# A change to a kernel

A Trainium2 kernel in raw Bass. Each change is traced through the code before it is run; then its result is given, and at the end why.

## The inputs

From the reference program:

~~~python
kernel_name = 'mk_decoder_preln_d1_seqx_r8_6490e1'
~~~

The reference program's inputs, by name, type and shape:

~~~text
x: float32 [16, 128, 256]
ctx_512: float32 [16, 128, 64]
L0_attn_Wr: float32 [256, 256]
L0_attn_br: float32 [256]
L0_attn_Wk: float32 [256, 256]
L0_attn_bk: float32 [256]
L0_attn_Wv: float32 [256, 256]
L0_attn_bv: float32 [256]
L0_attn_Wg: float32 [256, 256]
L0_attn_bg: float32 [256]
L0_attn_Wo: float32 [256, 256]
L0_attn_bo: float32 [256]
L0_attn_ln_g: float32 [256]
L0_attn_ln_b: float32 [256]
L0_attn_maa_k: float32 [256]
L0_attn_maa_v: float32 [256]
L0_attn_maa_r: float32 [256]
L0_attn_maa_g: float32 [256]
L0_attn_time_decay: float32 [32]
L0_attn_time_faaaa: float32 [32]
L0_xattn_Wq: float32 [256, 256]
L0_xattn_Wkv_expand: float32 [512, 64]
L0_xattn_Wout: float32 [256, 256]
L0_ffn_router_w: float32 [8, 256]
L0_ffn_w_gate: float32 [8, 256, 176]
L0_ffn_w_up: float32 [8, 256, 176]
L0_ffn_w_down: float32 [8, 176, 256]
L0_ffn_sw_gate: float32 [256, 704]
L0_ffn_sw_up: float32 [256, 704]
L0_ffn_sw_down: float32 [704, 256]
L0_ffn_shared_gate_w: float32 [256]
~~~

## The kernel

This version passes the check below. Parts that the changes do not touch are left out, as marked.

~~~python
from contextlib import ExitStack
import concourse.bass as bass
from concourse import mybir
F32 = mybir.dt.float32
F32R = mybir.dt.float32r
BF16 = mybir.dt.bfloat16
I32 = mybir.dt.int32
ALU = mybir.AluOpType
ACT = mybir.ActivationFunctionType
AX = mybir.AxisListType.X
P = 128
NEG = -1.0e30
def decoder_layer(nc, x, ctx_in, Wr, br, Wk, bk, Wv, bv, Wg, bg, Wo, bo, ln_g, ln_b,
                  maa_k, maa_v, maa_r, maa_g, time_decay, time_faaaa, Wq, Wkv, Wout,
                  router_w, w_gate, w_up, w_down, sw_gate, sw_up, sw_down, shared_gate_w, out):
    B, T, C = x.shape
    H = time_decay.shape[0]
# ... lines 18 to 21 left out
    E, _, I = w_gate.shape
    SI = sw_gate.shape[1]
    KC = C // P
    GB = 4
    NG = B // GB
    GT = GB * T
    HT = GT // 2
    NR = E * I
    NF = NR + SI
    FB = -(-NF // P)
    FP = FB * P
    FN = 2 * FB
# ... lines 34 to 38 left out
    with es:
# ... lines 40 to 45 left out
        def sem(name):
            return es.enter_context(nc.semaphore(name))
# ... lines 48 to 53 left out
        wGh = sb("wGh", [P, KC, FP], F32R)
        wUh = sb("wUh", [P, KC, FP], F32R)
        wGl, rawG = sb_with_view("wGl", "rawG", [P, KC, FP])
        wUl, rawU = sb_with_view("wUl", "rawU", [P, KC, FP])
        wDl, rawD = sb_with_view("wDl", "rawD", [P, FB, C])
        wDh, rawS = sb_with_view("wDh", "rawS", [P, FB, C])
# ... lines 60 to 74 left out
        xTf, pexB = sb_with_view("xTf", "pexB", [P, 2, KC, GT])
        hT = sb("hT", [P, 2, 2, HT], F32R)
        res = sb("res", [P, 2, GB, C], F32)
        hb = sb("hb", [P, 2, HT], F32)
        CWS = 3
        cwb = sb("cwb", [P, CWS, HT], F32)
        st = sb("st", [P, 2, GB, 6], F32)
        mv = sb("mv", [P, 2, GB, 2], F32)
        ve = sb("ve", [P, 2, GB], F32)
        rstd = sb("rstd", [P, 2, GB], F32)
        nm = sb("nm", [P, XH], F32)
        nm2 = sb("nm2", [P, 4, 2, XH], BF16)
        nmT = sb("nmT", [P, P], BF16)
# ... lines 88 to 94 stand in the diff
        XX = A[:, 2048:3072].rearrange("p (k b t) -> p k b t", k=KC, b=GB)
        vt = tokx
        gact = A[:, 3072:4096].rearrange("p (k n) -> p k n", k=KC)
        VW = 4 * N
        vpad = A[:, 4096:5120].rearrange("p (s n) -> p s n", s=2)
        rbd = A[:, 5120:6144].rearrange("p (s j t) -> p s j t", s=2, j=4)
        R2 = 6144
        xnT = A[:, R2:R2 + KC * GB * (T + 1)].rearrange("p (k b t) -> p k b t", k=KC, b=GB)
        xm = A[:, R2 + 1032:R2 + 3080].rearrange("p (s n) -> p s n", s=4)
        cwT = A[0:E + 1, R2 + 3080:R2 + 3080 + GT]
        att = A[:, R2:R2 + 4096].rearrange("p (s n) -> p s n", s=8)
# ... lines 106 to 131 left out
        tok2 = A[:, 5120:6144].rearrange("p (b c) -> p b c", b=GB)
        S = sb("S", [P, 400], F32)
# ... lines 134 to 153 left out
        cwD = nc.dram_tensor("cw_rows", (NG, E + 1, GT), F32, kind="Internal").ap()
        PSB = es.enter_context(nc.psum_tensor("bank", [P, 8, 512], F32))
        PS = [PSB[:, i, :] for i in range(8)]
# ... lines 157 to 244 left out
        xTf_hi = sem("xTf_hi")
# ... lines 246 to 249 left out
        r_step = sem("r_step")
        r_exp = sem("r_exp")
        cw_ready = sem("cw_ready")
        cw_turned = sem("cw_turned")
# ... lines 254 to 260 stand in the diff
        h_scaled = sem("h_scaled")
        h_hi = sem("h_hi")
        h_lo = sem("h_lo")
        down_done = sem("down_done")
        x3_ready = sem("x3_ready")
        out_done = sem("out_done")
        R_EXP = 14
        R_STEPS = 20
# ... lines 269 to 278 left out
        W_BANK = [0, 1, 5, 6, 7, 0, 1, 6, 7]
# ... lines 280 to 288 left out
        FW = [(wGh, wGl, rawG, 0, FP), (wGh, wGl, rawG, 1, FP), (wUh, wUl, rawU, 0, NU), (wUh, wUl, rawU, 1, NU)]
        FD = [(0, 6), (6, RB), (RB, RB + SB)]
        NFW = len(FW) + len(FD) + 1
        def split_part(n, pool_side):
            if n < 4:
                hi, lo, raw, k, width = FW[n]
# ... lines 295 to 303 left out
        def packed(n):
            return n % FB == FB - 1
        def hidden(n):
            return slice(0, P // 2) if packed(n) else slice(0, P)
        def up_part(bank, n):
            return bank[P // 2:P, 0:HT] if packed(n) else bank[:, HT:GT]
        def split_hi(n):
            if n < 4:
                hi, lo, raw, k, width = FW[n]
                return hi[:, k, 0:width], raw[:, k, 0:width]
            if n < 7:
                j0, j1 = FD[n - 4]
                return wDh[:, j0:j1, :], rawD[:, j0:j1, :]
            return wDh[0:64, FB - 1, :], rawD[0:64, FB - 1, :]
        def expert_rows(j):
            cuts = sorted({j * P, min((j + 1) * P, NF)} | {n * I for n in range(1, E + 1) if j * P < n * I < (j + 1) * P})
            return [(a - j * P, b - j * P, min(a // I, E)) for a, b in zip(cuts, cuts[1:])]
        def cw_bank(g):
            return 6 if g + 1 < NG else 1
        CW_DMAS = [len(expert_rows(n % FB)) for n in range(FN)]
# ... lines 324 to 338 stand in the diff
            for p, k in (("a", 2), ("b", 1), ("c", 2)):
                COUNT[f"x{b}{p}"] = k
        assert sum(COUNT.values()) == TICKS
        def ticks_at(g, point):
            first = sum(COUNT[p] for p in POINTS[:POINTS.index(point)])
            return range(first, first + COUNT[point])
        SPLIT_AT_END = dict(act=("y0",) + tuple(f"x{b}b" for b in range(GB)), pool=("n2", "y0") + tuple(f"x{b}b" for b in range(GB)))
        def split_late(engine, g, n):
            return 1 <= n <= FN and not any(n - 1 == ticks_at(g, p)[-1] for p in SPLIT_AT_END[engine])
        HIGH_AT = dict(n1=(3, 4), n2=(5, 6, 7))
        LOW_AT = dict(n5=(1, 2, 3), x0a=(0, 4, 5), r2=(6, 7))
        LOW_POOL_AT = dict(n5=(3,), x1c=(4,), x3c=(5, 6))
        @block.sync
        def _(sp):
            sp.dma_start(tokx, x[0:GB].rearrange("b t c -> t b c")).then_inc(x_in, 16)
            sp.dma_start(td, time_decay.partition_broadcast(P)).then_inc(decay_in, 16)
            sp.dma_start(bvB[:], bv.partition_broadcast(P)).then_inc(bias_in, 16)
            for n, v in ((MR, maa_r), (MK, maa_k), (MV, maa_v), (MG, maa_g), (BR, br), (BK, bk), (BG, bg)):
                with nc.allow_non_contiguous_dma(reason="256 values"):
                    sp.dma_start(cols[:, n, :], v.rearrange("(k p) -> p k", p=P)).then_inc(row_in, 16)
            sp.dma_start(tf, time_faaaa.partition_broadcast(P)).then_inc(row_in, 16)
            for d in range(2):
                sp.dma_start(kv_raw[:, :, d, :], Wkv.rearrange("(o p) l -> p o l", p=P)).then_inc(w_in[W_KV], 16)
            sp.wait_ge(rw_zero, 1)
            sp.dma_start(rw_raw[0:E, :], router_w).then_inc(w_in[W_RT], 16)
            sp.dma_start(rw_raw[E:E + 1, :], shared_gate_w.unsqueeze(0)).then_inc(w_in[W_RT], 16)
            for n, v in ((LNG, ln_g), (LNB, ln_b)):
                with nc.allow_non_contiguous_dma(reason="256 values"):
                    sp.dma_start(cols[:, n, :], v.rearrange("(k p) -> p k", p=P)).then_inc(edge_in, 16)
            sp.dma_start(boB[:], bo.partition_broadcast(P)).then_inc(edge_in, 16)
            for n in range(W_EARLY):
                sp.wait_ge(w_in[n], 16)
            for w, (raw, we, ws) in enumerate(((rawG, w_gate, sw_gate), (rawU, w_up, sw_up))):
                for k in range(KC):
                    ks = slice(k * P, (k + 1) * P)
                    sp.dma_start(raw[:, k, 0:NR].rearrange("p (e i) -> p e i", e=E), we[:, ks, :].rearrange("e p i -> p e i")).then_inc(f_in[2 * w + k], 16)
                    if w == 0:
                        sp.dma_start(raw[:, k, NR:NF], ws[ks, :]).then_inc(f_in[k], 16)
                        sp.dma_start(raw[:, k, NF:FP], sw_up[ks, NU - NR:SI]).then_inc(f_in[k], 16)
                    else:
                        sp.dma_start(raw[:, k, NR:NU], ws[ks, 0:NU - NR]).then_inc(f_in[2 + k], 16)
            for n, ((j0, j1), src) in enumerate(zip(FD, (wd, wd, sw_down))):
                s0 = (j0 - (RB if j0 >= RB else 0)) * P
                sp.dma_start(rawD[:, j0:j1, :], src[s0:s0 + (j1 - j0) * P, :].rearrange("(j p) c -> p j c", p=P)).then_inc(f_in[4 + n], 16)
            sp.dma_start(rawD[0:64, FB - 1, :], sw_down[SB * P:SI, :]).then_inc(f_in[7], 16)
            def ffn_tick(f, n):
                c = f * FN + n
                if n < FN:
                    if c >= CWS:
                        sp.wait_ge(h_scaled, c - CWS + 1)
                    for a, b, e in expert_rows(n % FB):
                        hs = slice((n // FB) * HT, (n // FB + 1) * HT)
                        sp.dma_start(cwb[a:b, c % CWS, :], cwD[f, e, hs].partition_broadcast(b - a)).then_inc(cwb_in[c % CWS], 16)
                for half, when in ((0, FB + 8), (1, TICKS - 1)):
                    if n == when:
                        sp.wait_ge(x3_ready, f * 2 + half + 1)
                        bs = slice(f * GB + 2 * half, f * GB + 2 * half + 2)
                        sp.dma_start(out[bs].rearrange("b t c -> t b c"), res[:, f % 2, 2 * half:2 * half + 2, :]).then_inc(out_done, 16)
            def point(g, name):
                if g:
                    for n in ticks_at(g, name):
                        ffn_tick(g - 1, n)
            for g in range(NG):
                sp.wait_ge(ctx_turned, g)
                sp.dma_start(cx[:], ctx_in[g * GB:(g + 1) * GB].rearrange("b t c -> t b c")).then_inc(ctx_arrived, 16)
                if g >= 2:
                    sp.wait_ge(out_done, 32 * (g - 1))
                sp.dma_start(res[:, g % 2], x[g * GB:(g + 1) * GB].rearrange("b t c -> t b c")).then_inc(xres_in, 16)
                for name in ("n0", "n1", "n2", "n3", "n4", "n5"):
                    point(g, name)
                if g + 1 < NG:
                    sp.wait_ge(vpad_ready, g * 8 + 8)
                    sp.wait_ge(y_part, g * 8 + 8)
                    sp.dma_start(tokx, x[(g + 1) * GB:(g + 2) * GB].rearrange("b t c -> t b c")).then_inc(x_in, 16)
                for b in range(GB):
                    for p in "abc":
                        point(g, f"x{b}{p}")
                point(g, "y0")
                for name in ("r0", "r1", "r2", "r3"):
                    point(g, name)
# ... lines 419 to 435 stand in the diff
            done = [0]
            def made(ins):
                done[0] += 1
                ins.then_inc(consts, 1)
# ... lines 440 to 477 left out
            def receptance(g, u):
# ... lines 479 to 487 left out
                pool.tensor_tensor(rbd[:, u % 2, :, :], rT[:, m, b * T:(b + 1) * T].unsqueeze(1).to_broadcast([P, 4, T]),
                                   mcol[:].unsqueeze(2).to_broadcast([P, 4, T]), ALU.mult).then_inc(rbd_ready, 1)
# ... lines 490 to 500 left out
            def decay_cut_half(n):
                hs = slice(n * H // 2, (n + 1) * H // 2)
# ... lines 503 to 505 left out
            def diagonal(n):
                hs = slice(H // 2 + n * H // 4, H // 2 + (n + 1) * H // 4)
# ... lines 508 to 514 left out
            def low_part(f, n):
                c = f * FN + n
                pool.wait_ge(h_hi, c + 1)
                hr = hidden(n)
                pool.tensor_tensor(hT[hr, c % 2, 1, :], hb[hr, c % 2, :], hT[hr, c % 2, 0, :].bitcast(F32),
                                   ALU.subtract).then_inc(h_lo, 1)
            def ffn_tick(f, n):
                if split_late("pool", f + 1, n):
                    low_part(f, n - 1)
                if n < FN:
                    c = f * FN + n
                    pool.wait_ge(gu_used, c + 1)
                    pool.wait_ge(cwb_in[c % CWS], cwb_landed(f, n))
                    hr = hidden(n)
                    pool.tensor_tensor(hb[hr, c % 2, :], hb[hr, c % 2, :], cwb[hr, c % CWS, :], ALU.mult).then_inc(h_scaled, 1)
            def split_low(n):
                pool.wait_ge(f_hi, n + 1)
                hi, lo, raw = split_part(n, True)
                pool.tensor_tensor(lo, raw, hi.bitcast(F32), ALU.subtract).then_inc(f_lo[1], 1)
            def point(g, name):
                if g:
                    for n in ticks_at(g, name):
                        ffn_tick(g - 1, n)
                    if name in SPLIT_AT_END["pool"]:
                        low_part(g - 1, n)
                else:
                    for n in LOW_POOL_AT.get(name, ()):
                        if name == "n5":
                            pool.wait_ge(xn_ready[1], GB)
                        split_low(n)
            for g in range(NG):
# ... lines 546 to 556 left out
                pool.tensor_tensor(res[:, g % 2], res[:, g % 2], boB[:].unsqueeze(1).to_broadcast([P, GB, C]), ALU.add).then_inc(xbo_ready, 1)
# ... lines 558 to 570 left out
                for b in range(GB):
                    point(g, f"x{b}a")
                    point(g, f"x{b}b")
                    for i in range(4):
                        pool.wait_ge(p_exp, g * 16 + 4 * b + i + 1)
                        e3 = weights_of(g, b)[:, i, :].rearrange("p (h t) -> p h t", h=4)
                        pool.affine_select(out=e3, in_=e3, compare_op=ALU.is_ge, fill=0.0, base=0,
                                           pattern=[[0, 4], [1, T]], channel_multiplier=-1).then_inc(p_ready, 1)
# ... lines 579 to 582 left out
                    point(g, f"x{b}c")
                point(g, "y0")
                layer_rstd(2, g)
                for name in ("r0", "r1", "r2", "r3"):
                    point(g, name)
# ... lines 588 to 608 stand in the diff
                act.dma_start(sq_raw[n], src.rearrange("(o p) i -> p o i", p=P)).then_inc(w_in[n], 16)
            act.wait_ge(decay_in, 16)
            act.activation(td, td, ACT.Exp).then_inc(td_exp, 1)
            def take_weight(n, dst):
                act.wait_ge(w_tp, n + 1)
                act.activation(dst, PS[W_BANK[n]][:, :].rearrange("p (i o) -> p i o", i=KC), ACT.Copy).then_inc(w_taken, 1)
# ... lines 615 to 617 left out
            def mixed_input(g):
                act.wait_ge(xn_turned[0], g * 4 + 4)
                act.wait_ge(edge_zero, g + 1)
                act.activation(xnT[:, 0, :, 1:T + 1], PS[2][:, :].rearrange("p (b t) -> p b t", b=GB), ACT.Copy).then_inc(xnT_act, 1)
# ... lines 622 to 630 left out
            def take_g(g):
                for m in range(2):
                    act.wait_ge(proj_done, g * 8 + 6 + m + 1)
                    act.activation(gact[:, m, :], PS[4 if m == 0 else 2][:, :], ACT.Silu, bias=cols[:, BG, m:m + 1]).then_inc(g_ready, 1)
            def pad_v(g, u):
                half, b = u // 4, u % 4
# ... lines 637 to 642 left out
                act.activation(vpad[:, u % 2, :].rearrange("p (h n) -> p h n", n=VW)[:, :, 0:N],
                               vt[:, b, half * P:(half + 1) * P].rearrange("p (h n) -> p h n", n=N), ACT.Copy).then_inc(vpad_ready, 1)
            def take_y(g, e):
# ... lines 646 to 648 left out
                act.activation(y_part_of(e), PS[4][:, 0:QT], ACT.Copy).then_inc(y_copied, 1)
                act.activation(y_sq, PS[4][:, 0:QT], ACT.Square).then_inc(y_squared, 1)
            def high_part(f, n):
                c = f * FN + n
                act.wait_ge(h_scaled, c + 1)
                if c >= 2:
                    act.wait_ge(down_done, c - 1)
                act.activation(hT[hidden(n), c % 2, 0, :], hb[hidden(n), c % 2, :], ACT.Copy).then_inc(h_hi, 1)
            def ffn_tick(f, n):
                if split_late("act", f + 1, n):
                    high_part(f, n - 1)
                if n < FN:
                    c = f * FN + n
                    act.wait_ge(gu_ready, c + 1)
# ... lines 663 to 673 stand in the diff
                    act.wait_ge(w_tp, 9)
                hi, raw = split_hi(n)
                act.activation(hi, raw, ACT.Copy).then_inc(f_hi, 1)
            def point(g, name):
                if g:
                    for n in ticks_at(g, name):
                        ffn_tick(g - 1, n)
                    if name in SPLIT_AT_END["act"]:
                        if name[0] == "x":
                            act.activation(spare, mhalf[:, 0:1], ACT.Exp).then_inc(exp_table, 1)
                        high_part(g - 1, n)
                else:
                    for n in HIGH_AT.get(name, ()):
                        split_high(n)
# ... lines 688 to 709 left out
            act.activation(wK[:], PS[W_BANK[W_KV]][:, :], ACT.Copy).then_inc(w_taken, 1)
            act.wait_ge(w_tp, W_RT + 1)
            act.activation(wR[:], PS[W_BANK[W_RT]][:, 0:KC * (E + 2)].rearrange("p (k e) -> p k e", k=KC), ACT.Copy).then_inc(w_taken, 1)
            take_g(0)
            for g in range(NG):
# ... lines 715 to 728 left out
                act.activation(cT, PS[0][:, 0:HT], ACT.Copy).then_inc(cT_ready, 1)
# ... lines 730 to 742 left out
                act.activation(xT1[:, 0, :], PS[1][:, :], ACT.Copy).then_inc(xT1_act, 1)
                point(g, "n5")
                for m in range(2):
                    act.wait_ge(qp_ready, g * 2 + m + 1)
                    act.activation(qT[:, m, :], PS[3 + m][:, :], ACT.Copy, scale=float(XD) ** -0.5).then_inc(q_ready, 1)
                if g == 0:
                    act.activation(spare, mhalf[:, 0:1], ACT.Exp).then_inc(exp_table, 1)
                def take_maxima(b):
                    act.wait_ge(nm_turned, g * 4 + b + 1)
                    act.activation(nmT[:], PS[score_base(g, b)].bitcast(BF16)[:, 0:P], ACT.Copy).then_inc(nmT_ready, 1)
# ... lines 753 to 760 left out
                def first_heads(b):
# ... lines 762 to 765 left out
                    act.activation(rec, src, ACT.Copy, scale=xcol[:, 1:2]).then_inc(o_copied, 1)
                    act.activation(yT[:, :, b * T:(b + 1) * T], src.rearrange("p (m t) -> p m t", m=KC), ACT.Copy, scale=xcol[:, 0:1]).then_inc(o_copied, 1)
# ... lines 768 to 783 left out
                        if b == GB - 1 and g + 1 < NG:
                            mixed_input(g + 1)
                        first_heads(b)
                if g == 0:
# ... lines 788 to 797 stand in the diff
                    take_rk(g + 1, 0)
                act.wait_ge(route_made, g + 1)
                act.activation(lgT, PS[0][:, 0:P], ACT.Copy).then_inc(route_copied, 1)
                if g + 1 < NG:
                    take_rk(g + 1, 1)
                act.wait_ge(r_step, g * R_STEPS + R_EXP)
                act.activation(r_e[:], r_z[:], ACT.Exp).then_inc(r_exp, 1)
# ... lines 805 to 823 stand in the diff
            def turn_weight(n):
                pe.wait_ge(w_in[n], 32 if n in (W_KV, W_RT) else 16)
                if n in W_SINCE:
                    pe.wait_ge(w_taken, taken_by_act(W_SINCE[n]))
                bank = PS[W_BANK[n]]
                if n == W_KV:
                    for o in range(4):
                        last = nc.tensor.transpose(bank[:, o * P:(o + 1) * P], kv_raw[:, o].rearrange("p d l -> p (d l)"), ident[:])
                elif n == W_RT:
# ... lines 833 to 841 left out
            def turn_norm(s, g, src, bank):
                for b in range(GB):
                    pe.wait_ge(xn_ready[s], g * 4 + b + 1)
                    for k in range(KC):
                        last = nc.tensor.transpose(PS[bank + k][:, b * T:(b + 1) * T], src[:, b, k * P:(k + 1) * P], ident[:])
                    last.then_inc(xn_turned[s], 1)
# ... lines 848 to 853 left out
            RING = [4, 2, 3]
            def project(g, i):
                for m in range(2):
                    n = 2 * i + m
                    bank = PS[RING[n % 3]]
# ... lines 859 to 866 left out
                    for k in range(KC):
# ... lines 868 to 874 left out
                        else:
                            last = mm(bank[:, :], wA[:, i, k, m * P:(m + 1) * P], xm[:, c % 4, :], start=k == 0, stop=k == 1)
                    last.then_inc(proj_done, 1)
            def three(out_ap, wh, wl, xh, xl, start, stop, skip=False):
                mm(out_ap, wh, xh, start=start, stop=False, skip_group_check=skip)
                mm(out_ap, wh, xl, start=False, stop=False, skip_group_check=skip)
                return mm(out_ap, wl, xh, start=False, stop=stop, skip_group_check=skip)
            def gate_up(f, n):
                c, hf, j = f * FN + n, n // FB, n % FB
                js, t = slice(j * P, (j + 1) * P), slice(hf * HT, (hf + 1) * HT)
                if n == 0:
# ... lines 886 to 898 stand in the diff
                        break
                    for k in range(KC):
                        last = three(bank[:, a:a + HT], wh[:, k, js], wl[:, k, js], xTf[:, 0, k, t], xTf[:, 1, k, t],
                                     k == 0, k == 1, True)
                last.then_inc(gu_ready, 1)
            def down(f, n):
                c, hf, j = f * FN + n, n // FB, n % FB
# ... lines 906 to 912 stand in the diff
                    t = slice(b * T, (b + 1) * T)
                    o = PS[7][:, b * C:(b + 1) * C]
                    mm(o, hi[:, t], wDh[hr, j, :], start=(j == 0 and b == 0), stop=False, skip_group_check=True)
# ... lines 916 to 921 stand in the diff
                if 2 <= n < FN + 2:
                    down(f, n - 2)
            def point(g, name):
                if g:
                    for n in ticks_at(g, name):
                        ffn_tick(g - 1, n)
# ... lines 928 to 943 left out
            for g in range(NG):
                def scores(u):
# ... lines 946 to 954 left out
                    for i in range(4):
# ... lines 956 to 958 left out
                        elif n == 4 and g >= 2:
                            pe.wait_ge(gu_used, (g - 1) * FN)
                        elif n == 5 and g:
                            pe.wait_ge(cwT_ready, g)
                        elif n == 6 and g >= 2:
                            pe.wait_ge(x3_ready, (g - 1) * 2)
                        rows = slice(32 * i, 32 * i + 32)
                        mm(PS[SCORE_BANKS[n % 7]][:, :], kT[rows, m, t], rbd[rows, u % 2, :, :], start=True, stop=True).then_inc(s_ready, 1)
# ... lines 967 to 978 left out
                def variance(e):
                    m, pair = e // 2, e % 2
# ... lines 981 to 1002 left out
                for m in range(2):
                    for e in range(2):
                        rows = slice(L * e, L * e + L)
                        mm(PS[1 + e][:, m * HT:(m + 1) * HT], wK[rows, m * P:(m + 1) * P], cT[rows, :], start=m == 0, stop=True,
                           skip_group_check=True).then_inc(kp_ready, 1)
# ... lines 1008 to 1023 left out
                for m in range(2):
                    for b in range(GB):
                        rows = slice(32 * b, 32 * b + 32)
                        last = mm(PS[spread + b][:, m * P:(m + 1) * P], headsel[rows, m, :], gn_y[rows, :], start=True, stop=True,
                                  skip_group_check=True)
# ... lines 1029 to 1062 left out
                def query_scores(b):
                    t = slice(b * T, (b + 1) * T)
                    for i in range(4):
# ... lines 1066 to 1073 left out
                        mm(PS[score_base(g, b) + i][:, :], identb[:], maskS[:].unsqueeze(1).to_broadcast([P, 4, P]), start=True, stop=False,
                           skip_group_check=True)
                        if b == 0 and i == 2:
                            pe.wait_ge(q_ready, g * 2 + 2)
                    for m in range(2):
                        for i in range(4):
                            rows = slice(32 * i, 32 * i + 32)
                            mm(PS[score_base(g, b) + i][:, m * 2 * P:(m + 1) * 2 * P], qT[rows, m, t], kbd[rows, m, :, t], start=False, stop=True,
                               skip_group_check=True).then_inc(x_scored, 1)
# ... lines 1083 to 1086 left out
                def key_scores(b):
# ... lines 1088 to 1094 left out
                    for h in range(4):
                        for i in range(4):
                            rows = slice(32 * i, 32 * i + 32)
                            last = mm(PS[score_base(g, b) + i][:, h * T:(h + 1) * T], kbd[rows, h // 2, h % 2, t], qT[rows, h // 2, t], start=False, stop=True,
                                      skip_group_check=True)
# ... lines 1100 to 1136 left out
                else:
                    for b in range(GB):
# ... lines 1139 to 1144 left out
                        if b == GB - 1 and g + 1 < NG:
                            pe.wait_ge(p_exp, g * 16 + 16)
                            turn_norm(0, g + 1, tokx, 2)
                        attend(b)
                if g == 0:
                    turn_norm(0, 1, tokx, 2)
                point(g, "y0")
# ... lines 1152 to 1168 stand in the diff
                for k in range(KC):
                    for z in range(2):
                        for b in range(GB):
                            last = mm(PS[0][32 * b:32 * b + E + 2, 0:P], wR[:, k, :], xTf[:, z, k, b * T:(b + 1) * T].bitcast(F32),
                                      start=k == 0 and z == 0, stop=k == 1 and z == 1, skip_group_check=True)
                last.then_inc(route_made, 1)
# ... lines 1175 to 1189 stand in the diff
                last.then_inc(cw_turned, 1)
# ... lines 1191 to 1202 stand in the diff
            def pair(bank):
                return bank[:, :].rearrange("p (b c) -> p b c", b=2)
            def half_stats(s, src, q):
                i = 0 if s == 0 else 1
                for b in (2 * q, 2 * q + 1):
                    nc.vector.bn_stats(st[:, i, b, :], src[:, b, :]).then_inc(ln_stats[s], 1)
            def half_means(s, g, q):
# ... lines 1210 to 1213 left out
                if q:
                    dve.wait_ge(ln_mean[s], g * 4 + GB)
                    ts(ve[:, i, :], mv[:, i, :, 1], LN_EPS, None, ALU.add).then_inc(ln_var[s], 1)
            def layer_stats(s, g, src):
# ... lines 1218 to 1224 left out
                ts(ve[:, i, :], mv[:, i, :, 1], LN_EPS, None, ALU.add).then_inc(ln_var[s], 1)
            def layer_apply(s, g, src, dst, batches=range(GB)):
                i = 0 if s == 0 else 1
                dve.wait_ge(ln_rstd[s], g + 1)
                for b in batches:
                    ts(dst[:, b, :], src[:, b, :], mv[:, i, b, 0:1], rstd[:, i, b:b + 1], ALU.subtract, ALU.mult).then_inc(xn_ready[s], 1)
            nc.vector.memset(rw_raw, 0.0).then_inc(rw_zero, 1)
            dve.wait_ge(consts, HEADVAR_MADE)
            nc.vector.tensor_reduce(mcol[:], headvar[:, 0, 0:P // N].rearrange("p (q j) -> p j q", j=4), AX, ALU.add).then_inc(head_step, 1)
            dve.wait_ge(head_step, 1)
            ts(mcol[:], mcol[:], float(N), None, ALU.mult).then_inc(mask_cols, 1)
            dve.wait_ge(mask_cols, 1)
            nc.vector.tensor_reduce(xcol[:], mcol[:].rearrange("p (w j) -> p w j", w=2), AX, ALU.add).then_inc(mask_cols, 1)
            dve.wait_ge(td_exp, 1)
            ts(td, td, 1.0e30, -1.0, ALU.min, ALU.mult).then_inc(td_neg, 1)
# ... lines 1240 to 1243 left out
            nc.vector.tensor_reduce(b_mean, bv_head, AX, ALU.add).then_inc(head_step, 1)
            dve.wait_ge(head_step, 2)
            ts(b_mean, b_mean, 1.0 / N, None, ALU.mult).then_inc(head_step, 1)
            layer_apply(0, 0, tokx, tokx)
            dve.wait_ge(head_step, 3)
            tt(bv_head, bv_head, b_mean.unsqueeze(2).to_broadcast([P, H, N]), ALU.subtract).then_inc(head_step, 1)
            def input_differences(g):
                dve.wait_ge(xn_turned[0], g * 4 + 4)
                dve.wait_ge(edge_zero, g + 1)
                nc.vector.tensor_copy(xnT[:, 1, :, 1:T + 1], PS[3][:, :].rearrange("p (b t) -> p b t", b=GB)).then_inc(xnT_dve, 1)
                dve.wait_ge(xnT_act, g + 1)
                tt(XX[:, 0], xnT[:, 0, :, 0:T], xnT[:, 0, :, 1:T + 1], ALU.subtract).then_inc(xx_ready, 1)
                dve.wait_ge(xnT_dve, g + 1)
                tt(XX[:, 1], xnT[:, 1, :, 0:T], xnT[:, 1, :, 1:T + 1], ALU.subtract).then_inc(xx_ready, 1)
            def mixed_input(g, c):
# ... lines 1259 to 1263 left out
                stt(xm[:, c % 4, :].rearrange("p (b t) -> p b t", b=GB), XX[:, k], cols[:, MR + i, k:k + 1],
                    xnT[:, k, :, 1:T + 1], ALU.mult, ALU.add).then_inc(xm_ready, 1)
# ... lines 1266 to 1296 left out
            def ffn_tick(f, n):
                if n - 2 in (FB - 1, FN - 1):
                    half = (n - 2) // FB
# ... lines 1300 to 1307 left out
            def point(g, name):
                if g:
                    for n in ticks_at(g, name):
                        ffn_tick(g - 1, n)
                else:
                    for n in LOW_AT.get(name, ()):
                        dve.wait_ge(f_hi, n + 1)
                        hi, lo, raw = split_part(n, False)
                        tt(lo, raw, hi.bitcast(F32), ALU.subtract).then_inc(f_lo[0], 1)
            for g in range(NG):
# ... lines 1318 to 1407 left out
                def attended(b):
# ... lines 1409 to 1413 left out
                    tt(yT[:, :, b * T:(b + 1) * T], PS[attend_bank(g, b)][:, 0:2 * P].rearrange("p (m t) -> p m t", m=KC),
                       rec.rearrange("p (m t) -> p m t", m=KC), ALU.mult).then_inc(yT_ready, 1)
                def second_heads(b):
                    src, y3 = PS[4][:, 2 * P:4 * P], yT[:, :, b * T:(b + 1) * T]
                    dve.wait_ge(o_copied, ((g - 1) * 4 + b) * 2 + 2)
                    stt(rec, src, xcol[:, 0:1], rec, ALU.mult, ALU.add).then_inc(sums_ready, 1)
                    stt(y3, src.rearrange("p (m t) -> p m t", m=KC), xcol[:, 1:2], y3, ALU.mult, ALU.add).then_inc(o_taken, 1)
                def normalised(b):
# ... lines 1422 to 1428 left out
                    tt(y3, y3, rec.rearrange("p (m t) -> p m t", m=KC), ALU.mult).then_inc(yT_ready, 1)
# ... lines 1430 to 1466 left out
                for q in range(2):
                    dve.wait_ge(wout_ready, g * 2 + q + 1)
                    tt(X[:, 2 * q:2 * q + 2, :], pair(PS[q]), X[:, 2 * q:2 * q + 2, :], ALU.add).then_inc(x2_ready, 1)
# ... lines 1470 to 1472 left out
                if g:
                    ffn_tick(g - 1, ticks_at(g, "r0")[0])
                if g + 1 < NG:
                    mixed_input(g + 1, 0)
                layer_apply(2, g, X, tok2)
                if g:
# ... lines 1479 to 1491 stand in the diff
                    for c in range(4, 8):
                        mixed_input(g + 1, c)
                steps = [0]
                def step(ins):
                    steps[0] += 1
                    ins.then_inc(r_step, 1)
                    dve.wait_ge(r_step, g * R_STEPS + steps[0])
# ... lines 1499 to 1513 left out
                step(ts(r_z[:, :, 1], lg[:, :, E], -1.0, None, ALU.mult))
                assert steps[0] == R_EXP
# ... lines 1516 to 1518 left out
                step(ts(r_d, r_e, 1.0, None, ALU.add))
                step(nc.vector.reciprocal(r_w, r_d))
                step(tt(r_z[:, :, 0], r_e[:, :, 0], r_w[:, :, 0], ALU.mult))
                step(tt(r_o1, r_o1, over(r_w[:, :, 0], E), ALU.mult))
                step(tt(r_o2, r_o2, over(r_z[:, :, 0], E), ALU.mult))
# ... lines 1524 to 1542 stand in the diff
          'L0_attn_maa_r', 'L0_attn_maa_g', 'L0_attn_time_decay', 'L0_attn_time_faaaa', 'L0_xattn_Wq', 'L0_xattn_Wkv_expand',
          'L0_xattn_Wout', 'L0_ffn_router_w', 'L0_ffn_w_gate', 'L0_ffn_w_up', 'L0_ffn_w_down', 'L0_ffn_sw_gate',
          'L0_ffn_sw_up', 'L0_ffn_sw_down', 'L0_ffn_shared_gate_w']
def kernel(**inputs):
    import numpy as np
# ... lines 1548 to 1560 left out
~~~

## The check

Each version is built for the chip and then run in the instruction-level simulator with its race detector on. The run must end, and the outputs must be finite and agree with the reference within bounds. A version can fail by a data race, a semaphore race, a deadlock, NaN or inf, wrong values, a read of memory that it has not written, or a refusal by the build. The simulator fills memory that was never written with NaN and refuses most reads of bytes that still belong to an earlier tile.

## Change 1, to the kernel above

~~~diff
--- before.py
+++ after.py
@@ -88,7 +88,7 @@
         cx = sb("cx", [P, GB, L], F32)
         at_A = -(-nc.sbuf_base // 32) * 32
         A = sb("A", [P, 10240], F32)
-        hT_last = nc.alloc_sbuf_tensor_at("hT_last", [P, 6, 2, HT], F32R, offset=at_A)
+        hT_last = nc.alloc_sbuf_tensor_at("hT_last", [P, 3, 2, GT], F32R, offset=at_A)
         rT = A[:, 0:1024].rearrange("p (m t) -> p m t", m=KC)
         kT = A[:, 1024:2048].rearrange("p (m t) -> p m t", m=KC)
         tokx = A[:, 2048:3072].rearrange("p (b c) -> p b c", b=GB)
@@ -254,7 +254,15 @@
         cwT_ready = sem("cwT_ready")
         cw_out = sem("cw_out")
         cwb_in = [sem(f"cwb_in{s}") for s in range(CWS)]
-        last_cwb_in = [sem(f"last_cwb_in{s}") for s in range(8)]
+        last_cwb_in = [sem(f"last_cwb_in{s}") for s in range(4)]
+        last_gate = sem("last_gate")
+        last_up = sem("last_up")
+        last_silu = sem("last_silu")
+        last_used = sem("last_used")
+        last_scaled = sem("last_scaled")
+        last_hi = sem("last_hi")
+        last_lo = sem("last_lo")
+        last_down = sem("last_down")
         gu_ready = sem("gu_ready")
         silu_done = sem("silu_done")
         gu_used = sem("gu_used")
@@ -324,15 +332,14 @@
         def cwb_landed(g, n):
             c = g * FN + n
             return 16 * sum(CW_DMAS[m % FN] for m in range(c % CWS, c + 1, CWS))
-        LAST_C = (NG - 1) * FN
-        AHEAD = 10
-        SILU_AHEAD = 8
-        LAST_BANKS = [5, 6, 2, 3, 4]
-        LAST_HB, LAST_HT, LAST_CW = 12, 6, 8
-        hb_last = A[:, R2:R2 + LAST_HB * HT].rearrange("p (s n) -> p s n", s=LAST_HB)
-        cwb_last = A[:, LAST_HT * 2 * HT:LAST_HT * 2 * HT + LAST_CW * HT].rearrange("p (s n) -> p s n", s=LAST_CW)
-        def last_cwb_landed(n):
-            return 16 * sum(CW_DMAS[m] for m in range(n % LAST_CW, n + 1, LAST_CW))
+        AHEAD = 5
+        LAST_PAIRS = [(5, 6), (2, 3), (4, 0)]
+        LAST_SUMS = (7, 1)
+        LAST_HB, LAST_HT, LAST_CW = 6, 3, 4
+        hb_last = A[:, R2:R2 + LAST_HB * GT].rearrange("p (s n) -> p s n", s=LAST_HB)
+        cwb_last = A[:, LAST_HT * 2 * GT:LAST_HT * 2 * GT + LAST_CW * GT].rearrange("p (s n) -> p s n", s=LAST_CW)
+        def last_cwb_landed(j):
+            return 16 * sum(CW_DMAS[m] for m in range(j % LAST_CW, j + 1, LAST_CW))
         POINTS = ["n0", "n1", "n2", "n3", "n4", "n5"] + [f"x{b}{p}" for b in range(GB) for p in "abc"] + ["y0", "r0", "r1", "r2", "r3"]
         COUNT = dict(n0=1, n1=2, n2=2, n3=2, n4=1, n5=1, y0=2, r0=2, r1=1, r2=1, r3=1)
         for b in range(GB):
@@ -419,17 +426,15 @@
                 sp.wait_ge(cwT_ready, g + 1)
                 sp.dma_start(cwD[g], cwT).then_inc(cw_out, 16)
                 sp.wait_ge(cw_out, 16 * (g + 1))
-            for n in range(FN):
-                if n >= LAST_CW:
-                    sp.wait_ge(h_scaled, LAST_C + n - LAST_CW + 1)
-                for a, b, e in expert_rows(n % FB):
-                    hs = slice((n // FB) * HT, (n // FB + 1) * HT)
-                    sp.dma_start(cwb_last[a:b, n % LAST_CW, :], cwD[NG - 1, e, hs].partition_broadcast(b - a)).then_inc(last_cwb_in[n % LAST_CW], 16)
-                if n == FN - 1:
-                    for half in range(2):
-                        sp.wait_ge(x3_ready, (NG - 1) * 2 + half + 1)
-                        bs = slice((NG - 1) * GB + 2 * half, (NG - 1) * GB + 2 * half + 2)
-                        sp.dma_start(out[bs].rearrange("b t c -> t b c"), res[:, (NG - 1) % 2, 2 * half:2 * half + 2, :]).then_inc(out_done, 16)
+            for j in range(FB):
+                if j >= LAST_CW:
+                    sp.wait_ge(last_scaled, j - LAST_CW + 1)
+                for a, b, e in expert_rows(j):
+                    sp.dma_start(cwb_last[a:b, j % LAST_CW, :], cwD[NG - 1, e].partition_broadcast(b - a)).then_inc(last_cwb_in[j % LAST_CW], 16)
+            for half in range(2):
+                sp.wait_ge(x3_ready, (NG - 1) * 2 + half + 1)
+                bs = slice((NG - 1) * GB + 2 * half, (NG - 1) * GB + 2 * half + 2)
+                sp.dma_start(out[bs].rearrange("b t c -> t b c"), res[:, (NG - 1) % 2, 2 * half:2 * half + 2, :]).then_inc(out_done, 16)
             sp.wait_ge(out_done, 32 * NG)
         @block.gpsimd
         def _(pool):
@@ -588,21 +593,11 @@
                 if g + 1 < NG:
                     receptance(g + 1, 0)
                     receptance(g + 1, 1)
-            def scale_last(n):
-                hr = hidden(n)
-                h = hb_last[hr, n % LAST_HB, :]
-                pool.wait_ge(gu_used, LAST_C + n + 1)
-                pool.wait_ge(last_cwb_in[n % LAST_CW], last_cwb_landed(n))
-                pool.tensor_tensor(h, h, cwb_last[hr, n % LAST_CW, :], ALU.mult).then_inc(h_scaled, 1)
-            scale_last(0)
-            scale_last(1)
-            for n in range(FN):
-                if n + 2 < FN:
-                    scale_last(n + 2)
-                pool.wait_ge(h_hi, LAST_C + n + 1)
-                hr = hidden(n)
-                pool.tensor_tensor(hT_last[hr, n % LAST_HT, 1, :], hb_last[hr, n % LAST_HB, :],
-                                   hT_last[hr, n % LAST_HT, 0, :].bitcast(F32), ALU.subtract).then_inc(h_lo, 1)
+            for j in range(FB):
+                hr = hidden(j)
+                pool.wait_ge(last_hi, j + 1)
+                pool.tensor_tensor(hT_last[hr, j % LAST_HT, 1, :], hb_last[hr, j % LAST_HB, :],
+                                   hT_last[hr, j % LAST_HT, 0, :].bitcast(F32), ALU.subtract).then_inc(last_lo, 1)
         @block.scalar
         def _(act):
             for n, src in enumerate(sq):
@@ -663,11 +658,14 @@
                     if c >= 2:
                         act.wait_ge(h_lo, c - 1)
                     act.activation(hb[hidden(n), c % 2, :], PS[5 + c % 2][hidden(n), 0:HT], ACT.Silu).then_inc(silu_done, 1)
-            def silu_last(n):
-                act.wait_ge(gu_ready, LAST_C + n + 1)
-                if n >= LAST_HB:
-                    act.wait_ge(h_lo, LAST_C + n - LAST_HB + 1)
-                act.activation(hb_last[hidden(n), n % LAST_HB, :], PS[LAST_BANKS[n % 5]][hidden(n), 0:HT], ACT.Silu).then_inc(silu_done, 1)
+            def silu_last(j):
+                if packed(j):
+                    act.wait_ge(last_up, j + 1)
+                else:
+                    act.wait_ge(last_gate, j + 1)
+                if j >= LAST_HB:
+                    act.wait_ge(last_lo, j - LAST_HB + 1)
+                act.activation(hb_last[hidden(j), j % LAST_HB, :], PS[LAST_PAIRS[j % 3][0]][hidden(j), :], ACT.Silu).then_inc(last_silu, 1)
             def split_high(n):
                 act.wait_ge(f_in[n], 48 if n < 2 else 32 if n < 4 else 16)
                 if n == 4:
@@ -788,10 +786,13 @@
                     mixed_input(1)
                 point(g, "y0")
                 point(g, "r0")
-                point(g, "r1")
+                if g + 1 < NG:
+                    point(g, "r1")
                 act.wait_ge(xn_turned[2], g * 4 + 4)
                 for k in range(2):
                     act.activation(xTf[:, 0, k, :], PS[k][:, :], ACT.Copy).then_inc(xTf_hi, 1)
+                if g == NG - 1:
+                    point(g, "r1")
                 point(g, "r2")
                 point(g, "r3")
                 if g + 1 < NG:
@@ -805,19 +806,19 @@
                 if g + 1 < NG:
                     take_g(g + 1)
                 if g == NG - 1:
-                    for n in range(3):
-                        silu_last(n)
+                    for j in range(2):
+                        silu_last(j)
                 act.wait_ge(cw_turned, g + 1)
                 act.activation(cwT, PS[cw_bank(g)][0:E + 1, :], ACT.Copy).then_inc(cwT_ready, 1)
-            for n in range(3, SILU_AHEAD):
-                silu_last(n)
-            for n in range(FN):
-                act.wait_ge(h_scaled, LAST_C + n + 1)
-                if n >= LAST_HT:
-                    act.wait_ge(down_done, LAST_C + n - LAST_HT + 1)
-                act.activation(hT_last[hidden(n), n % LAST_HT, 0, :], hb_last[hidden(n), n % LAST_HB, :], ACT.Copy).then_inc(h_hi, 1)
-                if n + SILU_AHEAD < FN:
-                    silu_last(n + SILU_AHEAD)
+            for j in range(2, AHEAD):
+                silu_last(j)
+            for j in range(FB):
+                act.wait_ge(last_scaled, j + 1)
+                if j >= LAST_HT:
+                    act.wait_ge(last_down, 2 * (j - LAST_HT + 1))
+                act.activation(hT_last[hidden(j), j % LAST_HT, 0, :], hb_last[hidden(j), j % LAST_HB, :], ACT.Copy).then_inc(last_hi, 1)
+                if j + AHEAD < FB:
+                    silu_last(j + AHEAD)
         @block.tensor
         def _(pe):
             mm = nc.tensor.matmul
@@ -886,13 +887,7 @@
                     pe.wait_ge(xTf_hi, f * 2 + 2)
                     pe.wait_ge(xTf_lo, f * 2 + 2)
                 bank = PS[5 + c % 2]
-                if f == NG - 1:
-                    bank = PS[LAST_BANKS[n % 5]]
-                    if n < 2:
-                        pe.wait_ge(gu_used, c - 1)
-                    elif n >= 5:
-                        pe.wait_ge(gu_used, c - 4)
-                elif c >= 2:
+                if c >= 2:
                     pe.wait_ge(gu_used, c - 1)
                 for a, wh, wl in ((0, wGh, wGl), (HT, wUh, wUl)):
                     if a and packed(n):
@@ -906,7 +901,7 @@
                 if j == 0 and c:
                     pe.wait_ge(x3_ready, f * 2 + hf)
                 pe.wait_ge(h_lo, c + 1)
-                h2 = hT[:, c % 2] if f < NG - 1 else hT_last[:, n % LAST_HT]
+                h2 = hT[:, c % 2]
                 hr = hidden(n)
                 hi, lo = h2[hr, 0, :], h2[hr, 1, :]
                 for b in range(2):
@@ -916,6 +911,34 @@
                     mm(o, hi[:, t], wDl[hr, j, :], start=False, stop=False, skip_group_check=True)
                     last = mm(o, lo[:, t], wDh[hr, j, :], start=False, stop=j == FB - 1, skip_group_check=True)
                 last.then_inc(down_done, 1)
+            def last_gate_up(j, up):
+                js = slice(j * P, (j + 1) * P)
+                if j >= 3:
+                    pe.wait_ge(last_used, j - 2)
+                elif j == 0:
+                    pe.wait_ge(gu_used, (NG - 1) * FN - 1 + up)
+                elif j == 2 and up:
+                    pe.wait_ge(r_step, (NG - 1) * R_STEPS + 1)
+                wh, wl = (wUh, wUl) if up else (wGh, wGl)
+                for k in range(KC):
+                    last = three(PS[LAST_PAIRS[j % 3][up]][:, :], wh[:, k, js], wl[:, k, js], xTf[:, 0, k, :], xTf[:, 1, k, :], k == 0, k == 1)
+                last.then_inc(last_up if up or packed(j) else last_gate, 1)
+            def last_down_part(j, half):
+                if half == 0:
+                    if j == 0:
+                        pe.wait_ge(x3_ready, (NG - 1) * 2)
+                    pe.wait_ge(last_lo, j + 1)
+                elif j == 0:
+                    pe.wait_ge(cwT_ready, NG)
+                hr = hidden(j)
+                hi, lo = hT_last[hr, j % LAST_HT, 0, :], hT_last[hr, j % LAST_HT, 1, :]
+                for b in range(2):
+                    t = slice((2 * half + b) * T, (2 * half + b + 1) * T)
+                    o = PS[LAST_SUMS[half]][:, b * C:(b + 1) * C]
+                    mm(o, hi[:, t], wDh[hr, j, :], start=(j == 0 and b == 0), stop=False, skip_group_check=True)
+                    mm(o, hi[:, t], wDl[hr, j, :], start=False, stop=False, skip_group_check=True)
+                    last = mm(o, lo[:, t], wDh[hr, j, :], start=False, stop=j == FB - 1, skip_group_check=True)
+                last.then_inc(last_down, 1)
             def ffn_tick(f, n):
                 if n < FN:
                     gate_up(f, n)
@@ -1152,17 +1175,16 @@
                 halves = 2 if g else 4
                 out_projection(yT, [(yT_ready, g * 4 + halves), (yT_ready, g * 4 + halves)], wX[:, 1], (0, 1), wout_ready)
                 point(g, "r0")
+                assert not g or ticks_at(g, "r1")[0] == FN - 1
                 if g:
-                    n = ticks_at(g, "r1")[0]
-                    assert n == FN - 1
-                    gate_up(g - 1, n)
+                    gate_up(g - 1, FN - 1)
                 turn_norm(2, g, tok2, 0)
                 if g:
-                    down(g - 1, n - 2)
+                    down(g - 1, FN - 3)
                 if g + 1 < NG:
                     project(g + 1, 0)
-                point(g, "r2")
                 if g + 1 < NG:
+                    point(g, "r2")
                     point(g, "r3")
                 pe.wait_ge(xTf_hi, g * 2 + 2)
                 pe.wait_ge(xTf_lo, g * 2 + 2)
@@ -1175,15 +1197,18 @@
                 if g + 1 < NG:
                     project(g + 1, 1)
                 else:
-                    point(g, "r3")
+                    point(g, "r2")
                 pe.wait_ge(route_copied, g + 1)
                 nc.tensor.transpose(PS[0][:, P:2 * P], lgT, ident[:]).then_inc(route_ready, 1)
                 if g + 1 < NG:
                     project(g + 1, 2)
                     project(g + 1, 3)
                 if g == NG - 1:
-                    for n in range(4):
-                        gate_up(g, n)
+                    last_gate_up(0, 0)
+                    last_gate_up(0, 1)
+                    point(g, "r3")
+                    last_gate_up(1, 0)
+                    last_gate_up(1, 1)
                 pe.wait_ge(cw_ready, g + 1)
                 for b in range(GB):
                     last = nc.tensor.transpose(PS[cw_bank(g)][0:E + 1, b * T:(b + 1) * T], cw[:, b, :], ident[:])
@@ -1191,12 +1216,17 @@
                 if g == 0:
                     pe.wait_ge(f_lo[0], NFW)
                     pe.wait_ge(f_lo[1], NFW - 1)
-            for n in range(4, AHEAD):
-                gate_up(NG - 1, n)
-            for n in range(FN):
-                if n + AHEAD < FN:
-                    gate_up(NG - 1, n + AHEAD)
-                down(NG - 1, n)
+            for j in range(2, AHEAD):
+                for up in range(2):
+                    last_gate_up(j, up)
+            for j in range(FB - 3):
+                for up in range(1 if packed(j + AHEAD) else 2) if j + AHEAD < FB else ():
+                    last_gate_up(j + AHEAD, up)
+                for half in range(2):
+                    last_down_part(j, half)
+            for half in range(2):
+                for j in range(FB - 3, FB):
+                    last_down_part(j, half)
         @block.vector
         def _(dve):
             tt, ts, stt = nc.vector.tensor_tensor, nc.vector.tensor_scalar, nc.vector.scalar_tensor_tensor
@@ -1479,13 +1509,15 @@
                     ffn_tick(g - 1, ticks_at(g, "r0")[1])
                 if g + 1 < NG:
                     mixed_input(g + 1, 1)
-                point(g, "r1")
                 if g + 1 < NG:
+                    point(g, "r1")
                     for c in range(2, 4):
                         mixed_input(g + 1, c)
                 for k in range(2):
                     dve.wait_ge(xTf_hi, g * 2 + k + 1)
                     tt(xTf[:, 1, k, :], PS[k][:, :], xTf[:, 0, k, :].bitcast(F32), ALU.subtract).then_inc(xTf_lo, 1)
+                if g == NG - 1:
+                    point(g, "r1")
                 point(g, "r2")
                 point(g, "r3")
                 if g + 1 < NG:
@@ -1524,19 +1556,29 @@
                 step(tt(cw[:, :, 0:E], r_o1, r_o2, ALU.add))
                 assert steps[0] == R_STEPS, steps[0]
                 nc.vector.tensor_copy(cw[:, :, E:E + 1], r_w[:, :, 1:2]).then_inc(cw_ready, 1)
-            def product_last(n):
-                dve.wait_ge(silu_done, LAST_C + n + 1)
-                h = hb_last[hidden(n), n % LAST_HB, :]
-                tt(h, h, up_part(PS[LAST_BANKS[n % 5]], n), ALU.mult).then_inc(gu_used, 1)
+            def product_last(j):
+                dve.wait_ge(last_silu, j + 1)
+                dve.wait_ge(last_up, j + 1)
+                gate, up = LAST_PAIRS[j % 3]
+                h = hb_last[hidden(j), j % LAST_HB, :]
+                tt(h, h, PS[gate][P // 2:P, :] if packed(j) else PS[up][:, :], ALU.mult).then_inc(last_used, 1)
+            def scale_last(j):
+                h = hb_last[hidden(j), j % LAST_HB, :]
+                dve.wait_ge(last_used, j + 1)
+                dve.wait_ge(last_cwb_in[j % LAST_CW], last_cwb_landed(j))
+                tt(h, h, cwb_last[hidden(j), j % LAST_CW, :], ALU.mult).then_inc(last_scaled, 1)
             def residual_last(half):
-                dve.wait_ge(down_done, LAST_C + (half + 1) * FB)
+                dve.wait_ge(last_down, 2 * FB - 3 if half == 0 else 2 * FB)
                 r = res[:, (NG - 1) % 2, 2 * half:2 * half + 2, :]
-                tt(r, pair(PS[7]), r, ALU.add).then_inc(x3_ready, 1)
-            for n in range(FN):
-                product_last(n)
-                if n == FB - 1 + AHEAD:
-                    residual_last(0)
-            residual_last(1)
+                tt(r, pair(PS[LAST_SUMS[half]]), r, ALU.add).then_inc(x3_ready, 1)
+            for j in range(AHEAD - 1):
+                product_last(j)
+            for j in range(FB):
+                scale_last(j)
+                if j + AHEAD - 1 < FB:
+                    product_last(j + AHEAD - 1)
+            for half in range(2):
+                residual_last(half)
     return nc
 INPUTS = ['x', 'ctx_512', 'L0_attn_Wr', 'L0_attn_br', 'L0_attn_Wk', 'L0_attn_bk', 'L0_attn_Wv', 'L0_attn_bv', 'L0_attn_Wg',
           'L0_attn_bg', 'L0_attn_Wo', 'L0_attn_bo', 'L0_attn_ln_g', 'L0_attn_ln_b', 'L0_attn_maa_k', 'L0_attn_maa_v',
~~~

### Trace

1. Hunks in order.
- `hT_last` becomes [P,3,2,GT] at `at_A`.
- `last_cwb_in` goes from 8 to 4 semaphores; eight `last_*` semaphores are added.
- The constants change to `AHEAD=5`, `LAST_PAIRS` (5,6),(2,3),(4,0), `LAST_SUMS` (7,1), and 6/3/4 slots of GT columns.
- SP: the tail broadcast goes per j into 4 slots, and the output DMAs follow.
- Pool: the tail keeps only the low part.
- ACT: `silu_last(j)`; r1 moves behind the xTf copy in the last group; the tail loop is new.
- PE: `gate_up` and `down` lose their last-group branches; `last_gate_up` and `last_down_part` are added; r2 and r3 move in the last group.
- DVE: r1 moves behind `xTf_lo`; `product_last` and `residual_last` are rewritten, and `scale_last` moves here from Pool.

2. Sizes. T=128, GT=512, HT=256. Ticks: n-points 9, x-points 20, y0 2 (29,30), r0 31,32, r1 33, r2 34, r3 35. The assert r1 == FN-1 gives FN=34, FB=17. That agrees with the old assert on the same tick. Only j=16 is packed.

3. Regions. hT_last is 3·2·512 = 3072 floats, A[0:3072]. cwb_last is A[3072:5120]. hb_last is A[6144:9216]. The old totals were 6·2·256, 8·256 and 12·256, so the ranges are identical. `cwT` begins at 6144+3080 = 9224, above 9216. SBUF does not grow.

4. Does moving r1 on ACT and DVE break xTf? PE runs `gate_up(g - 1, FN - 1)` with the old xTf, then `turn_norm(2, ...)`. ACT overwrites xTf after `act.wait_ge(xn_turned[2], g * 4 + 4)`. The Trainium skill says matmuls complete in program order, so the old read is over. Tick 33's gate and up stay in bank 6 until ACT and DVE read them. The next writer of bank 6 is `last_gate_up(0,1)`, which waits for gu_used (NG-1)·34, item 33. Gate 0 in bank 5 waits for (NG-1)·34-1, item 32. FN is even, so these are the right banks. `cw_bank(NG-1)` is 1, not 6.

5. Does the reordering form a cycle in the last group? PE: gate_up 33, turn_norm, down 31, xTf waits, route, down 32, route_copied, transpose, gate/up 0, down 33, gate/up 1, cw.
- Down 31 needs low_part 31: pool tick 32, from ACT high_part 31 at tick 32 in r0, before the xTf copy.
- xTf needs only turn_norm.
- Route needs xTf_hi and xTf_lo, both now ahead of r1.
- Down 32 needs h_lo 33. Pool tick 33 waits for h_hi 33, from ACT tick 33, whose scaled value comes from pool tick 32.
- ACT tick 33 runs silu 33, whose hb slot needs low_part 31.
- ACT tick 34 runs high_part 33. It needs h_scaled 34 (pool tick 33, after DVE product 33) and down 31, already issued.
- `route_copied` follows r3 on ACT, which has no work at tick 35.
- DVE tick 35 waits for down 33. PE reaches it after gate/up 0, whose gu_used came from DVE tick 33.
The DVE product body is partly left out; its place follows from the pool's gu_used wait on the same tick number. No cycle.

6. PSUM at the start of the tail. Banks 2 and 3 (j=1) are written after the route transpose, where the old code wrote its n=2 and n=3 over all 512 columns. Bank 4 (j=2) comes after the cw transposes, as n=4 did. Bank 0 is new. Its latest readers before that are ACT's lgT copy (`route_copied` waited), the xTf copies (waited), and the DVE router read. `pe.wait_ge(cw_ready, g + 1)` already follows every router step on DVE, so the r_step wait is merely redundant. Bank 1 is new as a sum bank. Its last reader is ACT's cwT copy, and half 1, j=0 waits `cwT_ready, NG`. Bank 7 waits for x3_ready (NG-1)·2, both earlier halves.

7. Bank reuse. j=3 (5,6) waits last_used 1, product 0. j=8 waits 6, product 5, pair 2. j=16 waits 14, product 13, pair 1. Each product waits for both `last_silu` and `last_up`, so both banks of a pair are released. Gate increments: j=0..15, 16 in all. `last_up`: 16 plus the packed one, 17. For j=16 ACT waits `last_up, 17`; for j=15 it waits `last_gate, 16`. They agree. No waiter needs last_gate 17.

8. Slots.
- hb: silu 6 waits last_lo 1, item 0; silu 16 waits 11, item 10, the same slot 4. The low part follows the high part, so both readers are finished.
- hT: high 3 waits last_down 2, both halves of 0. High 16 waits 28, and PE has issued 14·2 = 28 before the final split order. Without the change of order at 14 this count would be ambiguous; here blocks 14..16 are the only ones split and no wait asks between 28 and 31.
- cwb: j=4 waits last_scaled 1; j=16 waits 13, item 12, slot 0. The per-slot count sums `CW_DMAS[m]` for m = j%4, j%4+4, ..., j. The next fill of a slot starts only after its full count was consumed, so two fills do not share one semaphore in flight.

9. Tail progress. PE issues gates 0..4. Gate 4 needs product 1. ACT does silu 0,1 before cw_turned, and PE issues both gates before waiting on cw_ready. DVE reaches product 0 after cw_ready. It runs products 0..3, then scale 0, product 4. ACT: silu 2,3,4, then high 0, silu 5. PE: gate 5 needs product 2, then down 0. Middle, j=7: gate 12 needs product 9, which DVE issues in iteration 5; silu 9 follows high 4, whose slot needs down 1. Silu 12 needs low 6. All are earlier. Last: product 16 in DVE iteration 12 needs silu 16, behind high 11. Down 16 needs last_lo 17. The loops finish.

10. Same-engine hazards. `scale_last` reads the product: `dve.wait_ge(last_used, j + 1)` covers the DVE read-after-write the skill warns about. For j=16, h is partitions 0:64 in SBUF and PS[2][64:128] is PSUM, so there is one PSUM input and no pair of SBUF inputs in different quadrants. `cwb_last[hidden(j)]` starts at partition 0 as h does. Pool touches only SBUF. Does pool see the DVE's scaled data? Scaled → ACT wait → last_hi → pool wait closes it.

11. Does ACT's first write to hT_last pass old pool or PE users of A[0:3072]? Pool's earlier work ends with low_part 33, then h_lo, down 33, the DVE residual and later last_scaled. PE users are behind the same down. hb slot 1 now reaches A[6912:7168] before cw_turned, earlier than before. PE is past `last_gate_up(1,0)` by then, hence past down 33 and the route transpose; the r_step wait puts DVE past 14 router steps. The names defined in the left-out lines cannot be checked against that strip.

12. Sums. start is set only at j=0, b=0 and clears the whole bank's bits; b=1 then overwrites clear bits, and later writes accumulate. A half uses token slices (2·half+b)·T and residual batches 2·half+b, which match. `residual_last(0)` waits 2·17-3 = 31 = 28+3, the last matmul of half 0; half 1 waits 34. Bank 7 is read while PE writes bank 1: different banks.

13. Gate and up groups are each a full 512-column bank, six matmuls, with start first and stop last. N=512 fp32 fits one bank. wUh columns reach 16·128 = 2048 for j≤15; the packed block reads only wG, whose last 64 columns hold the up weights. Each broadcast covers expert_rows(16), rows 0:64.

14. Weighing: no count or bank fails. The riskiest accesses are half 1's writes into bank 1, closed by `pe.wait_ge(cwT_ready, NG)`, and bank 0 for up of j=2, closed by the cw_ready wait. What remains open is the A[6912:7168] strip against left-out names, and the group check now active on the tail's gate and up matmuls. The forecast is a pass.

Verdict before the run: it passes the check (chance of passing: 82 in 100).

### Result

The version passed the check. It also gave the right result on a Trainium2 chip.

## Why change 1 passed

A near version failed with a data race:

~~~text
RaceCondition: Single-core race (core 0)
WRITE(xTf) without proper synchronization with prior op READ(xTf) which is PE instruction #3972, but this WRITE is only synchronized with PE instructions through #3969.
Prior Instruction I-7419 :  PE Matmult out=[dt.float32@bank_set+3072:[[4096, 128], [1, 256]]] in=[dt.float32r@xTf_set+256:[[2048, 128], [1, 256]], dt.float32r@wGl_set+2048:[[4352, 128], [1, 128]]] start_tensor_calc=False stop_tensor_calc=False tile_size=(128, 128) tile_position=(0, 0) 
[cut]
~~~

From that version to this one:

~~~diff
--- before.py
+++ after.py
@@ -1177,9 +1177,7 @@
                 point(g, "r0")
                 assert not g or ticks_at(g, "r1")[0] == FN - 1
-                if g and g + 1 < NG:
+                if g:
                     gate_up(g - 1, FN - 1)
                 turn_norm(2, g, tok2, 0)
-                if g == NG - 1:
-                    gate_up(g - 1, FN - 1)
                 if g:
                     down(g - 1, FN - 3)
~~~

The easiest break was the last group's xTf overwrite. ACT now runs `point(g, "r1")` after the copies into `xTf[:, 0, k, :]`. Its `gu_ready` wait for item 33 therefore no longer stands before them. The order rests on PE alone: `gate_up(g - 1, FN - 1)` is issued before `turn_norm(2, g, tok2, 0)`, and ACT waits `xn_turned[2], g * 4 + 4`. The skill page on TensorE says matmuls complete in program order, so that count also covers item 33's reads.

The near version issued this `gate_up` after `turn_norm` when `g == NG - 1`. Its message fits: the prior matmul writes `bank_set+3072` (6·512, bank 6) from `xTf_set+256` (second half) with `wGl_set+2048` (16·128, the packed block), which is item 33. The WRITE was ordered only with PE instructions through #3969, while the read is #3972. The message does not name the writer; it is likely ACT's xTf copy.

The new tail holds by its counts: `last_used, j - 2` frees a bank pair, `2 * (j - LAST_HT + 1)` frees an hT slot, and `cwT_ready, NG` frees bank 1.

The trace in hindsight. The forecast was right. Step 4 decided it, naming the same order that the near version broke. Step 8 is false in "Without the change of order at 14 this count would be ambiguous": unsplit order also gives 14·2 = 28 for items 0 to 13; the split matters for 31, which `residual_last(0)` waits for. Step 13 is false in "Each broadcast covers expert_rows(16), rows 0:64": only j=16 does; j=0 to 15 use `expert_rows(j)` over 128 rows. Step 5 placed the DVE product by inference, and step 11 left the A[6912:7168] strip open, both because of left-out lines. The pass settles both doubts, and the group check, for the simulator; the chip run gave the right result.

To carry over. When a consumer's wait moves behind its overwrite of a matmul operand, check that every PE read of the old operand is issued before the PE instruction whose increment releases the overwrite.
